# A change to a kernel

A Trainium2 kernel in raw Bass. Each change is traced through the code before it is run; then its result is given, and at the end why.

## The inputs

From the reference program:

~~~python
kernel_name = 'mk_adj_ffn_d1_adj_r2_9b5b9e'
~~~

The reference program's inputs, by name, type and shape:

~~~text
x: float32 [64, 128, 256]
adj: float32 [128, 128]
L0_gnn_w3_w: float32 [256, 512]
L0_gnn_w3_b: float32 [256]
L0_gnn_u3_w: float32 [256, 256]
L0_gnn_u3_b: float32 [256]
L0_gnn_w4_w: float32 [256, 512]
L0_gnn_w4_b: float32 [256]
L0_gnn_w5_w: float32 [256, 512]
L0_gnn_w5_b: float32 [256]
L0_gnn_u5_w: float32 [256, 256]
L0_gnn_u5_b: float32 [256]
L0_ffn_W_fc1: float32 [512, 256]
L0_ffn_b_fc1: float32 [512]
L0_ffn_W_in: float32 [2048, 512]
L0_ffn_conv_w: float32 [1024, 4]
L0_ffn_conv_b: float32 [1024]
L0_ffn_W_xproj: float32 [64, 1024]
L0_ffn_W_dt: float32 [1024, 32]
L0_ffn_b_dt: float32 [1024]
L0_ffn_A_log: float32 [1024, 16]
L0_ffn_D: float32 [1024]
L0_ffn_W_out: float32 [512, 1024]
L0_ffn_W_fc2: float32 [256, 512]
L0_ffn_b_fc2: float32 [256]
~~~

## The kernel

This version passes the check below. Parts that the changes do not touch are left out, as marked.

~~~python
from collections import namedtuple
from contextlib import ExitStack
import concourse.bass as bass
from concourse import mybir
F32 = mybir.dt.float32
BF16 = mybir.dt.bfloat16
ALU = mybir.AluOpType
ACT = mybir.ActivationFunctionType
P = 128
B, L, D = 64, 128, 256
DM, DI, NS, DR = 512, 1024, 16, 32
TAPS = 4
GB = 2
G = B // GB
W = GB * L
F = D // P
M4 = DM // P
C = DI // P
Q = 4
NQ = NS // Q
STEPS = C * NQ
ROUNDS = 3
EPS = 1e-5
CAP = 30.0
GU = 2 + 5 * ROUNDS
PU_X, PU_DT, PU_B, PU_C = C, C + 1, C + 1 + C // 2, C + 1 + C // 2 + NS // 2
PU = PU_C + NS // 2
AT_T0, AT_ROUND, ROUND_STEPS = 2, 3, 8
AT_X1, AT_NORM2, AT_TX = 27, 29, 30
AT_U = 4
AT_X = AT_U + C + 3
AT_DT = AT_X + 2
AT_MIN = AT_DT + C // 2 + 1
AT_EXP, AT_MAX, AT_DU0 = AT_MIN + 1, AT_MIN + 3, AT_MIN + 4
AT_C = STEPS - 1
AT_B = AT_C - NQ
AT_SAVE = 8
AT_GATE7, AT_OUT, AT_ADD = 2, 3, 5
COLS = {}
_n = 0
for _name, _width in (("w3b", F), ("u3b", F), ("w4b", F), ("w5b", F), ("u5b", F), ("bfc1", M4),
# ... lines 42 to 44 left out
NCOLS = _n
Group = namedtuple("Group", "n half par")
def stage_group(j, h, lag):
    par = (h - lag) % 2
    g = Group(2 * j + (h - lag), j + (h - lag - par) // 2, par)
    return None if isinstance(g.n, int) and not 0 <= g.n < G else g
def bodies(eng, body):
    def one(j, h):
        body(*(stage_group(j, h, lag) for lag in range(4)))
    for i in range(4):
        one(i // 2, i % 2)
    with eng.Fori(2, G // 2) as j:
        one(j, 0)
        one(j, 1)
    for i in range(G, G + 3):
        one(i // 2, i % 2)
def wait(eng, sem, value):
    if not isinstance(value, int) or value > 0:
        eng.wait_ge(sem, value)
def build(nc, x, adjT, w3T, w4T, w5T, u3T, u5T, fc1, winT, wxT, wdtT, wout, fc2T, bfc2, cols, out):
    ctx = ExitStack()
    with ctx:
        def sb(name, shape, dt=F32):
            return ctx.enter_context(nc.sbuf_tensor(name, shape, dt))
        def ps(name, shape, dt=F32):
            return ctx.enter_context(nc.psum_tensor(name, shape, dt))
        def sem(name):
            return ctx.enter_context(nc.semaphore(name))
        adj_sb = sb("adj_sb", [P, L])
        w3s = sb("w3s", [P, F, D])
        w43 = sb("w43", [P, F, D])
        w5s = sb("w5s", [P, F, D])
        u3 = sb("u3", [P, F, D])
        u5h = sb("u5h", [P, F, D])
# ... lines 79 to 81 left out
        wf = sb("wf", [P, C, D])
        sel = sb("sel", [96, 2 * NS, P], BF16)
        ident = sb("ident", [P, P])
        par = sb("par", [P, NCOLS])
# ... lines 86 to 97 left out
        h_tok = sb("h_tok", [P, GB, D])
        hT = sb("hT", [P, F, W])
        a_sb = sb("a_sb", [P, F, W])
        tz = sb("tz", [P, F, W])
        tr = sb("tr", [P, F, W])
        hv = sb("hv", [P, F, W])
        x1 = sb("x1", [P, GB, D])
        x1b = sb("x1b", [P, 2, GB, D])
        xnT = sb("xnT", [P, F, W])
# ... lines 107 to 112 left out
        sz2 = sb("sz2", [P, 2, C, W])
        delta = sb("delta", [P, 2, C, W])
        sp = sb("sp", [P, C, W])
# ... lines 116 to 125 left out
        yp = ps("yp", [P, 2, 2, W])
        gb = ps("gb", [P, 2, W])
# ... lines 128 to 144 left out
        rstd_done = sem("rstd_done")
        normed = sem("normed")
        gnn_mm = sem("gnn_mm")
        gnn_read = sem("gnn_read")
# ... lines 149 to 153 left out
        proj_mm = sem("proj_mm")
        proj_read = sem("proj_read")
        conv_step = sem("conv_step")
        uth_done = sem("uth_done")
        u2_done = sem("u2_done")
# ... lines 159 to 167 left out
        delta_done = sem("delta_done")
# ... lines 169 to 175 left out
        summed = sem("summed")
        y_read = sem("y_read")
        y_gated = sem("y_gated")
        out_mm = sem("out_mm")
        out_added = sem("out_added")
        block = ctx.enter_context(nc.Block())
        LOADS = [(adj_sb[:, :], adjT), (par[:, :], cols),
# ... lines 183 to 194 left out
        N_LOAD = 16 * len(LOADS)
        N_CONST = 7
        N_PREP = 16
        N_WIN = F * (2 * DI // 512)
        N_WF = C // 2
        N_FUSED = N_WIN + N_WF + 1
        def col(name, i=0, n=1):
            a = COLS[name][0] + i
            return par[:, a:a + n]
# ... lines 204 to 206 left out
        def _(sp_eng):
            for dst, src in LOADS:
                sp_eng.dma_start(dst, src).then_inc(s_load, 16)
            def body(gn, pr, sc, tl):
                if gn:
                    wait(sp_eng, gnn_read, GU * gn.n - 2 * GU + GU - 1)
                    sp_eng.dma_start(xin[:, gn.par, :, :], x_v[gn.n]).then_inc(x_landed[gn.par], 16)
                if tl:
                    wait(sp_eng, out_added, tl.n + 1)
                    sp_eng.dma_start(out_v[tl.n], x1b[:, tl.par, :, :]).then_inc(out_stored, 16)
            bodies(sp_eng, body)
            sp_eng.wait_ge(out_stored, 16 * G)
        @block.tensor
        def _(pe):
# ... lines 221 to 250 left out
            pe.wait_ge(s_kept, N_FUSED)
            pe.wait_ge(s_const, N_CONST)
            pe.wait_ge(s_prep, N_PREP)
            def gates(pairs, first):
                for fo in range(F):
                    for i, (w, t) in enumerate(pairs):
                        for fi in range(F):
                            last = mm(gb[:, fo, :], w[:, fi, fo * P:(fo + 1) * P], t[:, fi, :],
                                      start=(first and fo == 0 and i == 0 and fi == 0),
                                      stop=(i == len(pairs) - 1 and fi == F - 1), skip_group_check=True)
                return last
            def gnn(g, n):
                def bank(use):
                    wait(pe, gnn_read, GU * g.n + use)
                if n == AT_T0:
                    pe.wait_ge(normed, 2 * g.n + 1)
                    bank(0)
                    for b in range(GB):
                        for f in range(F):
                            last = nc.tensor.transpose(gb[:, f, b * L:(b + 1) * L],
                                                       h_tok[:, b, f * P:(f + 1) * P], ident[:, :])
                    last.then_inc(gnn_mm, 1)
                k, at = divmod(n - AT_ROUND, ROUND_STEPS)
                if 0 <= k < ROUNDS:
                    if at == 0:
                        bank(1 + 5 * k)
                        for f in range(F):
                            for b in range(GB):
                                last = mm(gb[:, f, b * L:(b + 1) * L], h_tok[:, b, f * P:(f + 1) * P],
                                          adj_sb[:, :], start=True, stop=True, skip_group_check=True)
                        last.then_inc(gnn_mm, 1)
                    if at == 1:
                        bank(2 + 5 * k)
                        gates([(w3s, a_sb), (u3, hT)], True).then_inc(gnn_mm, 1)
                    if at == 2:
                        bank(3 + 5 * k)
                        gates([(w43, a_sb)], False).then_inc(gnn_mm, 1)
                    if at == 4:
                        bank(4 + 5 * k)
                        pe.wait_ge(rh_done, ROUNDS * g.n + k + 1)
                        gates([(w5s, a_sb), (u5h, tr)], True).then_inc(gnn_mm, 1)
                    if at == 7:
                        bank(5 + 5 * k)
                        pe.wait_ge(h_new, ROUNDS * g.n + k + 1)
                        gt = gb[:, :, :].rearrange("p a w -> p (a w)")
                        for b in range(GB):
                            for f in range(F):
                                last = nc.tensor.transpose(gt[:, b * D + f * P:b * D + (f + 1) * P],
                                                           hT[:, f, b * L:(b + 1) * L], ident[:, :])
                        last.then_inc(gnn_mm, 1)
                if n == AT_TX:
                    pe.wait_ge(normed, 2 * g.n + 2)
                    bank(GU - 1)
                    for b in range(GB):
                        for f in range(F):
                            last = nc.tensor.transpose(gb[:, f, b * L:(b + 1) * L],
                                                       h_tok[:, b, f * P:(f + 1) * P], ident[:, :])
                    last.then_inc(gnn_mm, 1)
            def proj_bank(g, use):
                wait(pe, proj_read, PU * g.n + use)
            def proj(g, n):
                p, z = divmod(n - AT_U, 2)
                if 0 <= p < C // 2:
                    if n == AT_U:
                        pe.wait_ge(gnn_read, GU * g.n + GU)
                    proj_bank(g, 2 * p + z)
                    for i in range(2):
                        e = (z * C + 2 * p + i) * P
                        for f in range(F):
                            last = mm(pb[:, i, :], win[:, f, e:e + P], xnT[:, f, :],
                                      start=(i == 0 and f == 0), stop=(f == F - 1), skip_group_check=True)
                    last.then_inc(proj_mm, 1)
                if n == AT_X:
                    pe.wait_ge(u2_done, C // 2 * g.n + C // 2)
                    proj_bank(g, PU_X)
                    for c in range(C):
                        last = mm(pb[0:2 * NS + DR, 0, :], wx[:, c, :], u2[:, g.par, c, :],
                                  start=(c == 0), stop=(c == C - 1))
                    last.then_inc(proj_mm, 1)
                p = n - AT_DT
                if 0 <= p < C // 2:
                    pe.wait_ge(dt_done, g.n + 1)
                    proj_bank(g, PU_DT + p)
                    for i in range(2):
                        c = 2 * p + i
                        last = mm(pb[:, i, :], wdt[:, c * P:(c + 1) * P], dt_sb[:, :],
                                  start=(i == 0), stop=True, skip_group_check=True)
                    last.then_inc(proj_mm, 1)
# ... lines 339 to 344 left out
            def rows(sc, pr, n, r):
                if pr and AT_B <= n < AT_C:
                    if n == AT_B and r == 0:
                        pe.wait_ge(split_done, pr.n + 1)
                    spread(pr, PU_B, 0, n - AT_B, r)
                if pr and n == AT_C:
                    spread(pr, PU_C, NS, 0, r)
                if sc and n < NQ - 1:
                    spread(sc, PU_C, NS, n + 1, r)
            def state_sum(g, m):
                c, q = divmod(m, NQ)
                if q == 0:
                    wait(pe, y_read, C * g.n + c - 1)
                    if c == 1:
                        wait(pe, out_added, g.n)
                src = hs if m % 2 else hc
                pe.wait_ge(hc_odd if m % 2 else hc_even, STEPS // 2 * g.n + m // 2 + 1)
                for s in range(Q):
                    last = mm(yp[:, c % 2, 0, :], ident[:, :], src[:, m // 2 % 2, s, :],
                              start=(q == 0 and s == 0), stop=(q == NQ - 1 and s == Q - 1))
                last.then_inc(summed, 1)
            def body(gn, pr, sc, tl):
                for n in range(STEPS):
                    rows(sc, pr, n, 0)
                    if n < 2 and tl:
                        state_sum(tl, STEPS - 2 + n)
                    if n >= 2 and sc:
                        state_sum(sc, n - 2)
                    rows(sc, pr, n, 1)
                    if gn:
                        gnn(gn, n)
                    if pr:
                        proj(pr, n)
                    if n == AT_OUT and tl:
                        pe.wait_ge(y_gated, C * tl.n + C)
                        for b in range(GB):
                            for c in range(C):
                                last = mm(yp[:, 1, b, :], sz2[:, tl.par, c, b * L:(b + 1) * L], wf[:, c, :],
                                          start=(b == 0 and c == 0), stop=(c == C - 1), skip_group_check=True)
                        last.then_inc(out_mm, 1)
            bodies(pe, body)
        @block.scalar
        def _(act):
# ... lines 388 to 406 left out
            def gnn(g, n):
                def filled(use):
                    act.wait_ge(gnn_mm, GU * g.n + use + 1)
                def gate(dst, bias, scale):
                    for fo in range(F):
                        last = fn(dst[:, fo, :], gb[:, fo, :], ACT.Tanh, bias=bias[:, fo:fo + 1], scale=scale)
                    last.then_inc(gnn_read, 1)
                if n == AT_T0:
                    filled(0)
                    fn(hT[:, :, :], gb[:, :, :], ACT.Copy).then_inc(gnn_read, 1)
                k, at = divmod(n - AT_ROUND, ROUND_STEPS)
                if 0 <= k < ROUNDS:
                    if at == 0:
                        filled(1 + 5 * k)
                        fn(a_sb[:, :, :], gb[:, :, :], ACT.Copy).then_inc(gnn_read, 1)
                    if at == 1:
                        filled(2 + 5 * k)
                        gate(tz, bz, 0.5)
                    if at == 2:
                        filled(3 + 5 * k)
                        gate(tr, br, 0.5)
                    if at == 4:
                        filled(4 + 5 * k)
                        gate(hv, bv, 1.0)
                    if at == 7 and k < ROUNDS - 1:
                        filled(5 + 5 * k)
                        fn(h_tok[:, :, :].rearrange("p b d -> p (b d)"),
                           gb[:, :, :].rearrange("p a w -> p (a w)"), ACT.Copy).then_inc(gnn_read, 1)
                if n == AT_TX:
                    filled(GU - 1)
                    fn(xnT[:, :, :], gb[:, :, :], ACT.Copy).then_inc(gnn_read, 1)
            def filled(g, use):
                act.wait_ge(proj_mm, PU * g.n + use + 1)
            def proj(g, n):
                p, odd = divmod(n - AT_U - 1, 2)
                if 0 <= p < C // 2 and not odd:
                    s = p % 2
                    wait(act, u2_done, C // 2 * g.n + p - 1)
                    filled(g, 2 * p)
                    for i in range(2):
                        c = 2 * p + i
                        fn(upad[:, s, i, :, TAPS - 1:TAPS - 1 + L],
                           pb[:, i, :].rearrange("p (b l) -> p b l", b=GB), ACT.Identity, bias=cu[:, c:c + 1])
                        last = fn(cv[:, s, i, :], pb[:, i, :], ACT.Identity, bias=wcu[:, c:c + 1],
                                  scale=col("convw", c * TAPS + TAPS - 1))
                    last.then_inc(proj_read, 1)
                if 0 <= p < C // 2 and odd:
                    wait(act, sz_done, C // 2 * g.n + p)
                    filled(g, 2 * p + 1)
                    for i in range(2):
                        c = 2 * p + i
                        last = fn(zb[:, i, :], pb[:, i, :], ACT.Identity, bias=cu[:, C + c:C + c + 1])
                    last.then_inc(proj_read, 1)
                    act.wait_ge(proj_read, PU * g.n + 2 * p + 2)
                    fn(zth[:, :, :], zb[:, :, :], ACT.Tanh, scale=0.5).then_inc(zth_done, 1)
                p, odd = divmod(n - AT_U - 3, 2)
                if 0 <= p < C // 2 and not odd:
                    act.wait_ge(conv_step, 3 * C * g.n + 6 * p + 6)
                    wait(act, u2_done, C // 2 * g.n + p)
                    fn(uth[:, :, :], cv[:, p % 2, :, :], ACT.Tanh, scale=0.5).then_inc(uth_done, 1)
                if n == AT_X + 1:
                    filled(g, PU_X)
                    fn(dt_sb[:, :], pb[2 * NS:2 * NS + DR, 0, :], ACT.Copy).then_inc(dt_done, 1)
                    fn(split[0:2 * NS, :], pb[0:2 * NS, 0, :], ACT.Copy).then_inc(hi_done, 1)
                if n == AT_X + 2:
                    act.wait_ge(proj_read, PU * g.n + PU_X + 1)
                    fn(split[2 * NS:4 * NS, :], rest[:, :], ACT.Copy)
                    fn(mid[:, :], rest[:, :], ACT.Copy).then_inc(mid_done, 1)
                p = n - AT_DT - 1
                if 0 <= p < C // 2:
                    filled(g, PU_DT + p)
                    for i in range(2):
                        c = 2 * p + i
                        last = fn(delta[:, g.par, c, :], pb[:, i, :], ACT.Identity, bias=col("bdt", c))
                    last.then_inc(proj_read, 1)
                if n == AT_EXP:
                    act.wait_ge(sp_min, g.n + 1)
                    fn(sp[:, :, :], sp[:, :, :], ACT.Exp).then_inc(sp_exp, 1)
                    act.wait_ge(sp_exp, g.n + 1)
                    fn(sp[:, :, :], sp[:, :, :], ACT.Ln, bias=1.0).then_inc(sp_ln, 1)
            def rows(sc, pr, n, r):
                if pr and AT_B <= n < AT_C:
                    q = n - AT_B
                    if r == 0:
                        wait(act, dbu_done, STEPS * pr.n - NQ + q + 1)
                    keep(pr, PU_B, 0, q, r)
                if pr and n == AT_C:
                    c_rows(pr, 0, r)
                if sc and n < NQ - 1:
                    c_rows(sc, n + 1, r)
# ... lines 497 to 503 left out
                fn(bc[:, which, s:s + 2, :], pb[:, :, :], ACT.Copy).then_inc(proj_read, 1)
            def decay(g, n):
                c, q = divmod(n, NQ)
                if n == 0:
                    act.wait_ge(delta_done, g.n + 1)
                if n % 2:
                    wait(act, scanned, STEPS * g.n + n - 1)
                else:
                    wait(act, dA_free, STEPS // 2 * g.n + n // 2)
                src = delta[:, g.par, c, :].rearrange("p (b l) -> p b l", b=GB)[:, :, 1:L]
                for i in range(Q):
                    last = fn(dA[:, n % 2, i, :, 1:L], src, ACT.Exp, scale=col("alog", c * NS + Q * q + i))
                last.then_inc(dA_done, 1)
            def body(gn, pr, sc, tl):
                for n in range(STEPS):
                    if n:
                        rows(sc, pr, n - 1, 1)
                    elif sc:
                        c_rows(sc, 0, 1)
                    if gn and n:
                        gnn(gn, n - 1)
                    if sc and n < STEPS - 1:
                        decay(sc, n + 1)
                    if pr and n == STEPS - 1:
                        decay(pr, 0)
                    if pr:
                        proj(pr, n)
                    rows(sc, pr, n, 0)
            bodies(act, body)
        @block.vector
        def _(dve):
# ... lines 535 to 574 left out
            def normalise(dst, src):
                for b in range(GB):
                    last = nc.vector.tensor_scalar(dst[:, b, :], src[:, b, :], mv[:, b, 0:1], rstd[:, b:b + 1],
                                                   ALU.subtract, ALU.mult)
                last.then_inc(normed, 1)
            def gnn(g, n):
                if n == 0:
                    dve.wait_ge(x_landed[g.par], 16 * g.half + 16)
                    norm_stats(xin[:, g.par, :, :], 2 * g.n + 1)
                if n == AT_T0:
                    dve.wait_ge(rstd_done, 2 * g.n + 1)
                    wait(dve, gnn_read, GU * g.n)
                    normalise(h_tok, xin[:, g.par, :, :])
                k, at = divmod(n - AT_ROUND, ROUND_STEPS)
                if 0 <= k < ROUNDS:
                    if at == 3:
                        dve.wait_ge(gnn_read, GU * g.n + 4 + 5 * k)
                        stt(tr[:, :, :], tr[:, :, :], 1.0, hT[:, :, :], ALU.add, ALU.mult).then_inc(rh_done, 1)
                    if at == 6:
                        dve.wait_ge(diff_done, ROUNDS * g.n + k + 1)
                        stt(hv[:, :, :], tz[:, :, :], 1.0, hv[:, :, :], ALU.add, ALU.mult).then_inc(gated, 1)
                        dve.wait_ge(gated, ROUNDS * g.n + k + 1)
                        stt(hT[:, :, :], hv[:, :, :], 0.5, hT[:, :, :], ALU.mult, ALU.add).then_inc(h_new, 1)
                if n == AT_X1:
                    dve.wait_ge(gnn_mm, GU * g.n + GU - 1)
                    wait(dve, x1_saved, g.n)
                    tt(x1[:, :, :].rearrange("p b d -> p (b d)"), gb[:, :, :].rearrange("p a w -> p (a w)"),
                       xin[:, g.par, :, :].rearrange("p b d -> p (b d)"), ALU.add).then_inc(gnn_read, 1)
                    dve.wait_ge(gnn_read, GU * g.n + GU - 1)
                    norm_stats(x1, 2 * g.n + 2)
                if n == AT_NORM2:
                    dve.wait_ge(rstd_done, 2 * g.n + 2)
                    normalise(h_tok, x1)
            def proj(g, n):
                p, odd = divmod(n - AT_U - 2, 2)
                if 0 <= p < C // 2 and not odd:
                    s = p % 2
                    dve.wait_ge(proj_read, PU * g.n + 2 * p + 1)
                    for k in range(TAPS - 1):
                        for i in range(2):
                            c = 2 * p + i
                            if k:
                                dve.wait_ge(conv_step, 3 * C * g.n + 6 * p + 2 * k - 1 + i)
                            acc = cv[:, s, i, :].rearrange("p (b l) -> p b l", b=GB)
                            stt(acc, upad[:, s, i, :, k:k + L], col("convw", c * TAPS + k), acc,
                                ALU.mult, ALU.add).then_inc(conv_step, 1)
                p, odd = divmod(n - AT_U - 3, 2)
                if 0 <= p < C // 2 and not odd:
                    dve.wait_ge(zth_done, C // 2 * g.n + p + 1)
                    if p == 0:
                        wait(dve, out_mm, g.n - 1)
                    stt(sz2[:, g.par, 2 * p:2 * p + 2, :], zth[:, :, :], 1.0, zb[:, :, :], ALU.add, ALU.mult)\
                        .then_inc(sz_done, 1)
                if 0 <= p < C // 2 and odd:
                    dve.wait_ge(uth_done, C // 2 * g.n + p + 1)
                    stt(u2[:, g.par, 2 * p:2 * p + 2, :], uth[:, :, :], 1.0, cv[:, p % 2, :, :],
                        ALU.add, ALU.mult).then_inc(u2_done, 1)
                if n == AT_X + 2:
                    dve.wait_ge(hi_done, g.n + 1)
                    tt(rest[:, :], pb[0:2 * NS, 0, :], split[0:2 * NS, :], ALU.subtract).then_inc(proj_read, 1)
                if n == AT_X + 3:
                    dve.wait_ge(mid_done, g.n + 1)
                    tt(split[4 * NS:6 * NS, :], rest[:, :], mid[:, :], ALU.subtract).then_inc(split_done, 1)
                if n == AT_MIN:
                    dve.wait_ge(proj_read, PU * g.n + PU_B)
                    nc.vector.tensor_scalar(sp[:, :, :], delta[:, g.par, :, :], CAP, None, ALU.min)\
                        .then_inc(sp_min, 1)
                if n == AT_MAX:
                    dve.wait_ge(sp_ln, g.n + 1)
                    tt(delta[:, g.par, :, :], delta[:, g.par, :, :], sp[:, :, :], ALU.max).then_inc(delta_done, 1)
                if n == AT_DU0:
                    dve.wait_ge(delta_done, g.n + 1)
                    wait(dve, dbu_done, STEPS * g.n - NQ)
                    input_scale(g, 0)
            def input_scale(g, c):
                tt(du[:, c % 2, :], delta[:, g.par, c, :], u2[:, g.par, c, :], ALU.mult).then_inc(du_done, 1)
# ... lines 651 to 661 left out
            def times_c(g, n):
                c, q = divmod(n, NQ)
                dve.wait_ge(scanned, STEPS * g.n + n + 1)
                if c == 0:
                    dve.wait_ge(proj_read, PU * g.n + PU_C + Q // 2 * (q + 1))
                wait(dve, summed, STEPS * g.n + n - 3)
                tt(hc[:, n // 2 % 2, :, :].rearrange("p s w -> p (s w)"),
                   dA[:, 0, :, :, :].rearrange("p s b l -> p (s b l)"),
                   bc[:, 1, Q * q:Q * q + Q, :].rearrange("p s w -> p (s w)"), ALU.mult).then_inc(hc_even, 1)
# ... lines 671 to 673 left out
                    .then_inc(dA_free, 1)
            def gate_y(g, c):
                dve.wait_ge(summed, STEPS * g.n + NQ * (c + 1))
                y = u2[:, g.par, c, :]
                stt(y, y, col("dskip", c), yp[:, c % 2, 0, :], ALU.mult, ALU.add)\
                    .then_inc(y_read, 1)
                dve.wait_ge(y_read, C * g.n + c + 1)
                tt(sz2[:, g.par, c, :], y, sz2[:, g.par, c, :], ALU.mult).then_inc(y_gated, 1)
            def body(gn, pr, sc, tl):
                for n in range(STEPS):
                    if sc:
                        scan(sc, n)
                    if gn:
                        gnn(gn, n)
                    if sc and n % 2 == 0:
                        times_c(sc, n)
                    if sc and n % NQ == 1 and n // NQ < C - 1:
                        c = n // NQ + 1
                        if c >= 2:
                            dve.wait_ge(dbu_done, STEPS * sc.n + NQ * (c - 1))
                        input_scale(sc, c)
                    if sc and n >= NQ + 3 and n % NQ == 3:
                        gate_y(sc, n // NQ - 1)
                    if tl and n == AT_GATE7:
                        gate_y(tl, C - 1)
                    if tl and n == AT_ADD:
                        dve.wait_ge(out_mm, tl.n + 1)
                        dve.wait_ge(x1_saved, tl.n + 1)
                        res = x1b[:, tl.par, :, :]
                        tt(res, yp[:, 1, :, :], res, ALU.add).then_inc(out_added, 1)
                    if sc and n % 2 == 0:
                        first_zeros(sc, n)
                    if pr:
                        proj(pr, n)
            bodies(dve, body)
        @block.gpsimd
        def _(pool):
# ... lines 711 to 728 left out
            def gnn(g, n):
                if n == 1:
                    rstd_of(2 * g.n + 1)
                k, at = divmod(n - AT_ROUND, ROUND_STEPS)
                if 0 <= k < ROUNDS and at == 5:
                    pool.wait_ge(gnn_read, GU * g.n + 5 + 5 * k)
                    tt(hv[:, :, :], hv[:, :, :], hT[:, :, :], ALU.subtract).then_inc(diff_done, 1)
                if n == AT_X1 + 1:
                    rstd_of(2 * g.n + 2)
# ... lines 738 to 746 left out
            def times_c(g, n):
                c, q = divmod(n, NQ)
                pool.wait_ge(scanned, STEPS * g.n + n + 1)
                if c == 0:
                    pool.wait_ge(proj_read, PU * g.n + PU_C + Q // 2 * (q + 1))
                h = hs[:, n // 2 % 2, :, :]
                tt(h, h, bc[:, 1, Q * q:Q * q + Q, :], ALU.mult).then_inc(hc_odd, 1)
            def body(gn, pr, sc, tl):
                for n in range(STEPS):
                    if gn:
                        gnn(gn, n)
                    if sc and n < STEPS - 1:
                        input_rows(sc, n + 1)
                    if pr and n == STEPS - 1:
                        input_rows(pr, 0)
                    if tl and n == 0:
                        times_c(tl, STEPS - 1)
                    if sc and n and n % 2 == 0:
                        times_c(sc, n - 1)
                    if pr and n == AT_SAVE:
                        pool.wait_ge(gnn_read, GU * pr.n + GU - 1)
                        wait(pool, out_stored, 16 * pr.n - 16)
                        tt(x1b[:, pr.par, :, :], x1[:, :, :],
                           bfc2_sb[:, :].unsqueeze(1).to_broadcast([P, GB, D]), ALU.add).then_inc(x1_saved, 1)
            bodies(pool, body)
def kernel(**inputs):
# ... lines 773 to 796 left out
    args = [nc.dram_tensor(f"in_{k}", v.shape, mybir.dt.from_np(v.dtype), kind="ExternalInput").ap()
            for k, v in arrays.items()]
    args.append(nc.dram_tensor("out_0", (B, L, D), F32, kind="ExternalOutput").ap())
# ... lines 800 to 803 left out
~~~

## The check

Each version is built for the chip and then run in the instruction-level simulator with its race detector on. The run must end, and the outputs must be finite and agree with the reference within bounds. A version can fail by a data race, a semaphore race, a deadlock, NaN or inf, wrong values, a read of memory that it has not written, or a refusal by the build. The simulator fills memory that was never written with NaN and refuses most reads of bytes that still belong to an earlier tile.

## Change 1, to the kernel above

~~~diff
--- before.py
+++ after.py
@@ -23,19 +23,26 @@
 EPS = 1e-5
 CAP = 30.0
 GU = 2 + 5 * ROUNDS
-PU_X, PU_DT, PU_B, PU_C = C, C + 1, C + 1 + C // 2, C + 1 + C // 2 + NS // 2
-PU = PU_C + NS // 2
-AT_T0, AT_ROUND, ROUND_STEPS = 2, 3, 8
-AT_X1, AT_NORM2, AT_TX = 27, 29, 30
-AT_U = 4
-AT_X = AT_U + C + 3
-AT_DT = AT_X + 2
-AT_MIN = AT_DT + C // 2 + 1
-AT_EXP, AT_MAX, AT_DU0 = AT_MIN + 1, AT_MIN + 3, AT_MIN + 4
+AT_T0, AT_ROUND, ROUND_STEPS = 2, 3, 9
+AT_A, AT_ZG, AT_RG, AT_HV, AT_RH, AT_DIFF, AT_T = 0, (1, 2), 3, (4, 5), 4, 7, 8
+AT_X1 = AT_ROUND + ROUNDS * ROUND_STEPS
+AT_U = (3, 6, 10, 12)
+AT_Z = (11, 15, 24, 26)
+AT_X = (16, 17)
+AT_DT = (19, 20, 21, 22)
+AT_MIN, AT_EXP, AT_LN, AT_MAX, AT_DU0 = 23, 24, 26, (27, 28), 29
 AT_C = STEPS - 1
 AT_B = AT_C - NQ
-AT_SAVE = 8
-AT_GATE7, AT_OUT, AT_ADD = 2, 3, 5
+AT_SAVE = 13
+AT_GATE7 = 2
+AT_OUT = tuple(range(2, 2 + 2 * NQ))
+AT_ADD = (7, 12)
+PROJ_ORDER = sorted(AT_U + AT_Z + AT_X[:1] + AT_DT)
+PU_U, PU_Z, PU_DT = ([PROJ_ORDER.index(n) for n in at] for at in (AT_U, AT_Z, AT_DT))
+PU_X = PROJ_ORDER.index(AT_X[0])
+PU_B = len(PROJ_ORDER)
+PU_C = PU_B + NS // 2
+PU = PU_C + NS // 2
 COLS = {}
 _n = 0
 for _name, _width in (("w3b", F), ("u3b", F), ("w4b", F), ("w5b", F), ("u5b", F), ("bfc1", M4),
@@ -212,7 +219,7 @@
                     wait(sp_eng, gnn_read, GU * gn.n - 2 * GU + GU - 1)
                     sp_eng.dma_start(xin[:, gn.par, :, :], x_v[gn.n]).then_inc(x_landed[gn.par], 16)
                 if tl:
-                    wait(sp_eng, out_added, tl.n + 1)
+                    wait(sp_eng, out_added, GB * (tl.n + 1))
                     sp_eng.dma_start(out_v[tl.n], x1b[:, tl.par, :, :]).then_inc(out_stored, 16)
             bodies(sp_eng, body)
             sp_eng.wait_ge(out_stored, 16 * G)
@@ -251,13 +258,13 @@
             pe.wait_ge(s_kept, N_FUSED)
             pe.wait_ge(s_const, N_CONST)
             pe.wait_ge(s_prep, N_PREP)
-            def gates(pairs, first):
+            def gates(pairs, first, final=True):
                 for fo in range(F):
                     for i, (w, t) in enumerate(pairs):
                         for fi in range(F):
                             last = mm(gb[:, fo, :], w[:, fi, fo * P:(fo + 1) * P], t[:, fi, :],
                                       start=(first and fo == 0 and i == 0 and fi == 0),
-                                      stop=(i == len(pairs) - 1 and fi == F - 1), skip_group_check=True)
+                                      stop=(final and i == len(pairs) - 1 and fi == F - 1), skip_group_check=True)
                 return last
             def gnn(g, n):
                 def bank(use):
@@ -272,24 +279,28 @@
                     last.then_inc(gnn_mm, 1)
                 k, at = divmod(n - AT_ROUND, ROUND_STEPS)
                 if 0 <= k < ROUNDS:
-                    if at == 0:
+                    if at == AT_A:
                         bank(1 + 5 * k)
                         for f in range(F):
                             for b in range(GB):
                                 last = mm(gb[:, f, b * L:(b + 1) * L], h_tok[:, b, f * P:(f + 1) * P],
                                           adj_sb[:, :], start=True, stop=True, skip_group_check=True)
                         last.then_inc(gnn_mm, 1)
-                    if at == 1:
+                    if at == AT_ZG[0]:
                         bank(2 + 5 * k)
-                        gates([(w3s, a_sb), (u3, hT)], True).then_inc(gnn_mm, 1)
-                    if at == 2:
+                        gates([(w3s, a_sb)], True, False)
+                    if at == AT_ZG[1]:
+                        gates([(u3, hT)], False).then_inc(gnn_mm, 1)
+                    if at == AT_RG:
                         bank(3 + 5 * k)
                         gates([(w43, a_sb)], False).then_inc(gnn_mm, 1)
-                    if at == 4:
+                    if at == AT_HV[0]:
                         bank(4 + 5 * k)
+                        gates([(w5s, a_sb)], True, False)
+                    if at == AT_HV[1]:
                         pe.wait_ge(rh_done, ROUNDS * g.n + k + 1)
-                        gates([(w5s, a_sb), (u5h, tr)], True).then_inc(gnn_mm, 1)
-                    if at == 7:
+                        gates([(u5h, tr)], False).then_inc(gnn_mm, 1)
+                    if at == AT_T:
                         bank(5 + 5 * k)
                         pe.wait_ge(h_new, ROUNDS * g.n + k + 1)
                         gt = gb[:, :, :].rearrange("p a w -> p (a w)")
@@ -298,39 +309,42 @@
                                 last = nc.tensor.transpose(gt[:, b * D + f * P:b * D + (f + 1) * P],
                                                            hT[:, f, b * L:(b + 1) * L], ident[:, :])
                         last.then_inc(gnn_mm, 1)
-                if n == AT_TX:
-                    pe.wait_ge(normed, 2 * g.n + 2)
-                    bank(GU - 1)
-                    for b in range(GB):
-                        for f in range(F):
-                            last = nc.tensor.transpose(gb[:, f, b * L:(b + 1) * L],
-                                                       h_tok[:, b, f * P:(f + 1) * P], ident[:, :])
-                    last.then_inc(gnn_mm, 1)
+            def norm2_turned(g):
+                pe.wait_ge(normed, 2 * g.n + 2)
+                pe.wait_ge(gnn_read, GU * g.n + GU - 1)
+                for b in range(GB):
+                    for f in range(F):
+                        last = nc.tensor.transpose(gb[:, f, b * L:(b + 1) * L],
+                                                   h_tok[:, b, f * P:(f + 1) * P], ident[:, :])
+                last.then_inc(gnn_mm, 1)
             def proj_bank(g, use):
                 wait(pe, proj_read, PU * g.n + use)
             def proj(g, n):
-                p, z = divmod(n - AT_U, 2)
-                if 0 <= p < C // 2:
-                    if n == AT_U:
+                if n in AT_U or n in AT_Z:
+                    if n == AT_U[0]:
                         pe.wait_ge(gnn_read, GU * g.n + GU)
-                    proj_bank(g, 2 * p + z)
+                    proj_bank(g, PROJ_ORDER.index(n))
+                    first = 2 * AT_U.index(n) if n in AT_U else C + 2 * AT_Z.index(n)
                     for i in range(2):
-                        e = (z * C + 2 * p + i) * P
+                        e = (first + i) * P
                         for f in range(F):
                             last = mm(pb[:, i, :], win[:, f, e:e + P], xnT[:, f, :],
                                       start=(i == 0 and f == 0), stop=(f == F - 1), skip_group_check=True)
                     last.then_inc(proj_mm, 1)
-                if n == AT_X:
-                    pe.wait_ge(u2_done, C // 2 * g.n + C // 2)
-                    proj_bank(g, PU_X)
-                    for c in range(C):
+                if n in AT_X:
+                    half = AT_X.index(n)
+                    pe.wait_ge(u2_done, C // 2 * g.n + C // 4 * (half + 1))
+                    if half == 0:
+                        proj_bank(g, PU_X)
+                    for c in range(half * C // 2, (half + 1) * C // 2):
                         last = mm(pb[0:2 * NS + DR, 0, :], wx[:, c, :], u2[:, g.par, c, :],
                                   start=(c == 0), stop=(c == C - 1))
-                    last.then_inc(proj_mm, 1)
-                p = n - AT_DT
-                if 0 <= p < C // 2:
+                    if half:
+                        last.then_inc(proj_mm, 1)
+                if n in AT_DT:
                     pe.wait_ge(dt_done, g.n + 1)
-                    proj_bank(g, PU_DT + p)
+                    p = AT_DT.index(n)
+                    proj_bank(g, PU_DT[p])
                     for i in range(2):
                         c = 2 * p + i
                         last = mm(pb[:, i, :], wdt[:, c * P:(c + 1) * P], dt_sb[:, :],
@@ -355,14 +369,27 @@
                 c, q = divmod(m, NQ)
                 if q == 0:
                     wait(pe, y_read, C * g.n + c - 1)
-                    if c == 1:
-                        wait(pe, out_added, g.n)
+                    if GB <= c < 2 * GB:
+                        wait(pe, out_added, GB * g.n - 2 * GB + c + 1)
                 src = hs if m % 2 else hc
                 pe.wait_ge(hc_odd if m % 2 else hc_even, STEPS // 2 * g.n + m // 2 + 1)
                 for s in range(Q):
                     last = mm(yp[:, c % 2, 0, :], ident[:, :], src[:, m // 2 % 2, s, :],
                               start=(q == 0 and s == 0), stop=(q == NQ - 1 and s == Q - 1))
                 last.then_inc(summed, 1)
+            def out_part(g, part, alone):
+                b, c0 = divmod(part * GB * C // len(AT_OUT), C)
+                if alone and c0 == 0 and b == 0:
+                    pe.wait_ge(y_read, C * g.n + C - 1)
+                if alone and c0 == 0 and b == 1:
+                    pe.wait_ge(y_read, C * g.n + C)
+                for c in range(c0, c0 + GB * C // len(AT_OUT)):
+                    if b == 0:
+                        pe.wait_ge(y_gated, C * g.n + c + 1)
+                    last = mm(yp[:, b, 1, :], sz2[:, g.par, c, b * L:(b + 1) * L], wf[:, c, :],
+                              start=(alone and c == 0), stop=(c == C - 1), skip_group_check=True)
+                if c == C - 1:
+                    last.then_inc(out_mm, 1)
             def body(gn, pr, sc, tl):
                 for n in range(STEPS):
                     rows(sc, pr, n, 0)
@@ -371,17 +398,14 @@
                     if n >= 2 and sc:
                         state_sum(sc, n - 2)
                     rows(sc, pr, n, 1)
+                    if pr and n == 0:
+                        norm2_turned(pr)
                     if gn:
                         gnn(gn, n)
                     if pr:
                         proj(pr, n)
-                    if n == AT_OUT and tl:
-                        pe.wait_ge(y_gated, C * tl.n + C)
-                        for b in range(GB):
-                            for c in range(C):
-                                last = mm(yp[:, 1, b, :], sz2[:, tl.par, c, b * L:(b + 1) * L], wf[:, c, :],
-                                          start=(b == 0 and c == 0), stop=(c == C - 1), skip_group_check=True)
-                        last.then_inc(out_mm, 1)
+                    if tl and n in AT_OUT:
+                        out_part(tl, AT_OUT.index(n), not sc)
             bodies(pe, body)
         @block.scalar
         def _(act):
@@ -416,33 +440,33 @@
                     fn(hT[:, :, :], gb[:, :, :], ACT.Copy).then_inc(gnn_read, 1)
                 k, at = divmod(n - AT_ROUND, ROUND_STEPS)
                 if 0 <= k < ROUNDS:
-                    if at == 0:
+                    if at == AT_A:
                         filled(1 + 5 * k)
                         fn(a_sb[:, :, :], gb[:, :, :], ACT.Copy).then_inc(gnn_read, 1)
-                    if at == 1:
+                    if at == AT_ZG[1]:
                         filled(2 + 5 * k)
                         gate(tz, bz, 0.5)
-                    if at == 2:
+                    if at == AT_RG:
                         filled(3 + 5 * k)
                         gate(tr, br, 0.5)
-                    if at == 4:
+                    if at == AT_HV[1]:
                         filled(4 + 5 * k)
                         gate(hv, bv, 1.0)
-                    if at == 7 and k < ROUNDS - 1:
+                    if at == AT_T and k < ROUNDS - 1:
                         filled(5 + 5 * k)
                         fn(h_tok[:, :, :].rearrange("p b d -> p (b d)"),
                            gb[:, :, :].rearrange("p a w -> p (a w)"), ACT.Copy).then_inc(gnn_read, 1)
-                if n == AT_TX:
-                    filled(GU - 1)
-                    fn(xnT[:, :, :], gb[:, :, :], ACT.Copy).then_inc(gnn_read, 1)
+            def norm2_kept(g):
+                act.wait_ge(gnn_mm, GU * g.n + GU)
+                fn(xnT[:, :, :], gb[:, :, :], ACT.Copy).then_inc(gnn_read, 1)
             def filled(g, use):
                 act.wait_ge(proj_mm, PU * g.n + use + 1)
             def proj(g, n):
-                p, odd = divmod(n - AT_U - 1, 2)
-                if 0 <= p < C // 2 and not odd:
+                if n - 1 in AT_U:
+                    p = AT_U.index(n - 1)
                     s = p % 2
                     wait(act, u2_done, C // 2 * g.n + p - 1)
-                    filled(g, 2 * p)
+                    filled(g, PU_U[p])
                     for i in range(2):
                         c = 2 * p + i
                         fn(upad[:, s, i, :, TAPS - 1:TAPS - 1 + L],
@@ -450,31 +474,32 @@
                         last = fn(cv[:, s, i, :], pb[:, i, :], ACT.Identity, bias=wcu[:, c:c + 1],
                                   scale=col("convw", c * TAPS + TAPS - 1))
                     last.then_inc(proj_read, 1)
-                if 0 <= p < C // 2 and odd:
+                if n - 1 in AT_Z:
+                    p = AT_Z.index(n - 1)
                     wait(act, sz_done, C // 2 * g.n + p)
-                    filled(g, 2 * p + 1)
+                    filled(g, PU_Z[p])
                     for i in range(2):
                         c = 2 * p + i
                         last = fn(zb[:, i, :], pb[:, i, :], ACT.Identity, bias=cu[:, C + c:C + c + 1])
                     last.then_inc(proj_read, 1)
-                    act.wait_ge(proj_read, PU * g.n + 2 * p + 2)
+                    act.wait_ge(proj_read, PU * g.n + PU_Z[p] + 1)
                     fn(zth[:, :, :], zb[:, :, :], ACT.Tanh, scale=0.5).then_inc(zth_done, 1)
-                p, odd = divmod(n - AT_U - 3, 2)
-                if 0 <= p < C // 2 and not odd:
+                if n - 3 in AT_U:
+                    p = AT_U.index(n - 3)
                     act.wait_ge(conv_step, 3 * C * g.n + 6 * p + 6)
                     wait(act, u2_done, C // 2 * g.n + p)
                     fn(uth[:, :, :], cv[:, p % 2, :, :], ACT.Tanh, scale=0.5).then_inc(uth_done, 1)
-                if n == AT_X + 1:
+                if n == AT_X[1] + 1:
                     filled(g, PU_X)
                     fn(dt_sb[:, :], pb[2 * NS:2 * NS + DR, 0, :], ACT.Copy).then_inc(dt_done, 1)
                     fn(split[0:2 * NS, :], pb[0:2 * NS, 0, :], ACT.Copy).then_inc(hi_done, 1)
-                if n == AT_X + 2:
+                if n == AT_X[1] + 2:
                     act.wait_ge(proj_read, PU * g.n + PU_X + 1)
                     fn(split[2 * NS:4 * NS, :], rest[:, :], ACT.Copy)
                     fn(mid[:, :], rest[:, :], ACT.Copy).then_inc(mid_done, 1)
-                p = n - AT_DT - 1
-                if 0 <= p < C // 2:
-                    filled(g, PU_DT + p)
+                if n - 1 in AT_DT:
+                    p = AT_DT.index(n - 1)
+                    filled(g, PU_DT[p])
                     for i in range(2):
                         c = 2 * p + i
                         last = fn(delta[:, g.par, c, :], pb[:, i, :], ACT.Identity, bias=col("bdt", c))
@@ -482,6 +507,7 @@
                 if n == AT_EXP:
                     act.wait_ge(sp_min, g.n + 1)
                     fn(sp[:, :, :], sp[:, :, :], ACT.Exp).then_inc(sp_exp, 1)
+                if n == AT_LN:
                     act.wait_ge(sp_exp, g.n + 1)
                     fn(sp[:, :, :], sp[:, :, :], ACT.Ln, bias=1.0).then_inc(sp_ln, 1)
             def rows(sc, pr, n, r):
@@ -504,8 +530,8 @@
                 fn(bc[:, which, s:s + 2, :], pb[:, :, :], ACT.Copy).then_inc(proj_read, 1)
             def decay(g, n):
                 c, q = divmod(n, NQ)
-                if n == 0:
-                    act.wait_ge(delta_done, g.n + 1)
+                if n % (STEPS // 2) == 0:
+                    act.wait_ge(delta_done, 2 * g.n + 2 * n // STEPS + 1)
                 if n % 2:
                     wait(act, scanned, STEPS * g.n + n - 1)
                 else:
@@ -520,12 +546,14 @@
                         rows(sc, pr, n - 1, 1)
                     elif sc:
                         c_rows(sc, 0, 1)
-                    if gn and n:
-                        gnn(gn, n - 1)
                     if sc and n < STEPS - 1:
                         decay(sc, n + 1)
                     if pr and n == STEPS - 1:
                         decay(pr, 0)
+                    if pr and n == 1:
+                        norm2_kept(pr)
+                    if gn and n:
+                        gnn(gn, n - 1)
                     if pr:
                         proj(pr, n)
                     rows(sc, pr, n, 0)
@@ -587,10 +615,10 @@
                     normalise(h_tok, xin[:, g.par, :, :])
                 k, at = divmod(n - AT_ROUND, ROUND_STEPS)
                 if 0 <= k < ROUNDS:
-                    if at == 3:
+                    if at == AT_RH:
                         dve.wait_ge(gnn_read, GU * g.n + 4 + 5 * k)
                         stt(tr[:, :, :], tr[:, :, :], 1.0, hT[:, :, :], ALU.add, ALU.mult).then_inc(rh_done, 1)
-                    if at == 6:
+                    if at == AT_T:
                         dve.wait_ge(diff_done, ROUNDS * g.n + k + 1)
                         stt(hv[:, :, :], tz[:, :, :], 1.0, hv[:, :, :], ALU.add, ALU.mult).then_inc(gated, 1)
                         dve.wait_ge(gated, ROUNDS * g.n + k + 1)
@@ -602,14 +630,11 @@
                        xin[:, g.par, :, :].rearrange("p b d -> p (b d)"), ALU.add).then_inc(gnn_read, 1)
                     dve.wait_ge(gnn_read, GU * g.n + GU - 1)
                     norm_stats(x1, 2 * g.n + 2)
-                if n == AT_NORM2:
-                    dve.wait_ge(rstd_done, 2 * g.n + 2)
-                    normalise(h_tok, x1)
             def proj(g, n):
-                p, odd = divmod(n - AT_U - 2, 2)
-                if 0 <= p < C // 2 and not odd:
+                if n - 2 in AT_U:
+                    p = AT_U.index(n - 2)
                     s = p % 2
-                    dve.wait_ge(proj_read, PU * g.n + 2 * p + 1)
+                    dve.wait_ge(proj_read, PU * g.n + PU_U[p] + 1)
                     for k in range(TAPS - 1):
                         for i in range(2):
                             c = 2 * p + i
@@ -618,32 +643,36 @@
                             acc = cv[:, s, i, :].rearrange("p (b l) -> p b l", b=GB)
                             stt(acc, upad[:, s, i, :, k:k + L], col("convw", c * TAPS + k), acc,
                                 ALU.mult, ALU.add).then_inc(conv_step, 1)
-                p, odd = divmod(n - AT_U - 3, 2)
-                if 0 <= p < C // 2 and not odd:
+                if n - 2 in AT_Z:
+                    p = AT_Z.index(n - 2)
                     dve.wait_ge(zth_done, C // 2 * g.n + p + 1)
                     if p == 0:
-                        wait(dve, out_mm, g.n - 1)
+                        wait(dve, out_mm, GB * (g.n - 1))
                     stt(sz2[:, g.par, 2 * p:2 * p + 2, :], zth[:, :, :], 1.0, zb[:, :, :], ALU.add, ALU.mult)\
                         .then_inc(sz_done, 1)
-                if 0 <= p < C // 2 and odd:
+                if n - 4 in AT_U:
+                    p = AT_U.index(n - 4)
                     dve.wait_ge(uth_done, C // 2 * g.n + p + 1)
                     stt(u2[:, g.par, 2 * p:2 * p + 2, :], uth[:, :, :], 1.0, cv[:, p % 2, :, :],
                         ALU.add, ALU.mult).then_inc(u2_done, 1)
-                if n == AT_X + 2:
+                if n == AT_X[1] + 2:
                     dve.wait_ge(hi_done, g.n + 1)
                     tt(rest[:, :], pb[0:2 * NS, 0, :], split[0:2 * NS, :], ALU.subtract).then_inc(proj_read, 1)
-                if n == AT_X + 3:
+                if n == AT_X[1] + 3:
                     dve.wait_ge(mid_done, g.n + 1)
                     tt(split[4 * NS:6 * NS, :], rest[:, :], mid[:, :], ALU.subtract).then_inc(split_done, 1)
                 if n == AT_MIN:
-                    dve.wait_ge(proj_read, PU * g.n + PU_B)
+                    dve.wait_ge(proj_read, PU * g.n + PU_DT[-1] + 1)
                     nc.vector.tensor_scalar(sp[:, :, :], delta[:, g.par, :, :], CAP, None, ALU.min)\
                         .then_inc(sp_min, 1)
-                if n == AT_MAX:
+                if n in AT_MAX:
+                    half = AT_MAX.index(n)
                     dve.wait_ge(sp_ln, g.n + 1)
-                    tt(delta[:, g.par, :, :], delta[:, g.par, :, :], sp[:, :, :], ALU.max).then_inc(delta_done, 1)
+                    cs = slice(half * C // 2, (half + 1) * C // 2)
+                    tt(delta[:, g.par, cs, :], delta[:, g.par, cs, :], sp[:, cs, :], ALU.max)\
+                        .then_inc(delta_done, 1)
                 if n == AT_DU0:
-                    dve.wait_ge(delta_done, g.n + 1)
+                    dve.wait_ge(delta_done, 2 * g.n + 1)
                     wait(dve, dbu_done, STEPS * g.n - NQ)
                     input_scale(g, 0)
             def input_scale(g, c):
@@ -674,6 +703,8 @@
                     .then_inc(dA_free, 1)
             def gate_y(g, c):
                 dve.wait_ge(summed, STEPS * g.n + NQ * (c + 1))
+                if c < GB:
+                    wait(dve, out_mm, GB * g.n - GB + c + 1)
                 y = u2[:, g.par, c, :]
                 stt(y, y, col("dskip", c), yp[:, c % 2, 0, :], ALU.mult, ALU.add)\
                     .then_inc(y_read, 1)
@@ -683,12 +714,17 @@
                 for n in range(STEPS):
                     if sc:
                         scan(sc, n)
+                    if pr and n == 0:
+                        dve.wait_ge(rstd_done, 2 * pr.n + 2)
+                        normalise(h_tok, x1)
                     if gn:
                         gnn(gn, n)
                     if sc and n % 2 == 0:
                         times_c(sc, n)
                     if sc and n % NQ == 1 and n // NQ < C - 1:
                         c = n // NQ + 1
+                        if c == C // 2:
+                            dve.wait_ge(delta_done, 2 * sc.n + 2)
                         if c >= 2:
                             dve.wait_ge(dbu_done, STEPS * sc.n + NQ * (c - 1))
                         input_scale(sc, c)
@@ -696,11 +732,12 @@
                         gate_y(sc, n // NQ - 1)
                     if tl and n == AT_GATE7:
                         gate_y(tl, C - 1)
-                    if tl and n == AT_ADD:
-                        dve.wait_ge(out_mm, tl.n + 1)
+                    if tl and n in AT_ADD:
+                        b = AT_ADD.index(n)
+                        dve.wait_ge(out_mm, GB * tl.n + b + 1)
                         dve.wait_ge(x1_saved, tl.n + 1)
-                        res = x1b[:, tl.par, :, :]
-                        tt(res, yp[:, 1, :, :], res, ALU.add).then_inc(out_added, 1)
+                        res = x1b[:, tl.par, b, :]
+                        tt(res, yp[:, b, 1, :], res, ALU.add).then_inc(out_added, 1)
                     if sc and n % 2 == 0:
                         first_zeros(sc, n)
                     if pr:
@@ -730,7 +767,7 @@
                 if n == 1:
                     rstd_of(2 * g.n + 1)
                 k, at = divmod(n - AT_ROUND, ROUND_STEPS)
-                if 0 <= k < ROUNDS and at == 5:
+                if 0 <= k < ROUNDS and at == AT_DIFF:
                     pool.wait_ge(gnn_read, GU * g.n + 5 + 5 * k)
                     tt(hv[:, :, :], hv[:, :, :], hT[:, :, :], ALU.subtract).then_inc(diff_done, 1)
                 if n == AT_X1 + 1:
@@ -753,8 +790,6 @@
                 tt(h, h, bc[:, 1, Q * q:Q * q + Q, :], ALU.mult).then_inc(hc_odd, 1)
             def body(gn, pr, sc, tl):
                 for n in range(STEPS):
-                    if gn:
-                        gnn(gn, n)
                     if sc and n < STEPS - 1:
                         input_rows(sc, n + 1)
                     if pr and n == STEPS - 1:
@@ -763,6 +798,8 @@
                         times_c(tl, STEPS - 1)
                     if sc and n and n % 2 == 0:
                         times_c(sc, n - 1)
+                    if gn:
+                        gnn(gn, n)
                     if pr and n == AT_SAVE:
                         pool.wait_ge(gnn_read, GU * pr.n + GU - 1)
                         wait(pool, out_stored, 16 * pr.n - 16)
~~~

### Trace

1. The diff in order.
 - Constants: a round takes 9 steps, AT_X1 becomes 30, projection steps become tuples, and PU indices come from PROJ_ORDER.
 - SP: the store waits on `out_added` at GB per group.
 - PE: gates are split in bank gb, norm2 moves to step 0 of the next body, U/Z/X/DT are rescheduled in pb, and `state_sum` has new waits. `out_part` writes `yp[:, b, 1, :]` over steps 2..9.
 - ACT: new steps, decay before gnn, `norm2_kept`, and Exp and Ln split.
 - DVE: normalise at step 0, `delta_done` twice per group, `gate_y` waits on `out_mm`, and the add is halved.
 - Pool: gnn comes after input_rows and times_c, and the save is at step 13.
 - Left out, hence not judged: c_rows, first_zeros, input_rows, keep, norm_stats, rstd_of, scan, spread, stage_group.

2. Projection numbering. STEPS = 32. Sorted steps are 3,6,10,11,12,15,16,19,20,21,22,24,26. So PU_U = 0,1,2,4, PU_Z = 3,5,11,12, PU_X = 6, PU_DT = 7..10, PU_B = 13, PU_C = 21 and PU = 29. The C rows of sc end on PE at step 2 (`n < NQ - 1`), before pr's first use at step 3. On ACT the last C row is at the start of step 3 and the first U read at step 4. PE, ACT and the DVE read at PU_X therefore count in the same order. Each use waits for all earlier reads, so increments of `proj_read` from two engines never overlap.

3. Do the U buffers hold? ACT writes cv at 4,7,11,13; DVE convolves at 5,8,12,14; ACT runs tanh at 6,9,13,15; DVE forms u2 at 7,10,14,16. For p=3, ACT step 13 waits `u2_done` 4g+2, given at DVE 10. Its tanh at 15 waits 4g+3, given at DVE 14. The `conv_step` wait of 24g+24 is given at DVE 14. All are earlier steps. For z, ACT steps 12,16,25,27 meet DVE 13,17,26,28, and zb is guarded by `sz_done`.

4. X in halves: PE step 16 needs `u2_done` 4g+2 and step 17 needs 4g+4 (DVE 16). No other pb use falls between them, since PROJ_ORDER gives X one entry and the next is 19. `start` stands at c=0 and `stop` at c=7. ACT 18 copies, DVE 19 subtracts after `hi_done`, ACT 19 waits `proj_read` 29g+7, and DVE 20 finishes. DVE 19 needs only decay 19, issued at ACT 18, so there is no cycle.

5. xnT is now read by Z at steps 24 and 26. Can the next `norm2_kept` overwrite it early? It waits `gnn_mm` GU*g+GU, posted by transposes that PE issues at the next body's step 0. The Trainium skill's TensorE page states that matmuls complete in program order, so the Z matmuls are finished.

6. Delta: ACT reads DT at 20..23, and index 10 gives `proj_read` 29g+11, the value MIN waits for at 23. Exp 24, Ln 26, max 27 and 28. `2 * n // STEPS` is 0 at n=0 and 1 at n=16, giving waits 2g+1 and 2g+2. Step 16 is c=4, the first channel of half 1. DVE takes 2g+2 at `c == C // 2`. DU0 at 29 uses c=0 under 2g+1. Every reader of a half is covered.

7. GNN counts: T0 gives 1, rounds 0 and 1 give 10, and round 2 gives four, so 15. The x1 add makes 16 and xnT 17 = GU. The last transpose is on PE at 29, x1 on DVE at 30, rstd on Pool at 31, and normalise at step 0 of the next body. `norm2_turned` waits for 16 reads, and T0 of gn waits for 17 per earlier group. h_tok is rewritten at DVE 2 under `gnn_read` GU*g, after the xnT copy.

8. Split gates: gb is 2*256*4 = 2048 bytes, one bank. The first w3s matmul with `start` clears the bank's bits, fo=1 overwrites, and u3 accumulates on both. R adds w43 onto that sum, as it did. HV starts again, after `bank(4 + 5 * k)`. The u5h part waits `rh_done` and alone increments `gnn_mm`, so ACT cannot see half a sum.

9. ACT now runs decay before gnn. Is there a cycle with RH? DVE step s waits for the R read, done at ACT step s. Before it, decay(s+1) waits `scanned` s when s+1 is odd, or `dA_free` (s+1)/2 when even. Both look like DVE step s-1 or earlier, though the increment's definition is partly left out. At s=16 (round 1, at=4), decay 17 needs 16 scans, finished at DVE 15. At T, DVE s waits Pool s-1, which waits the hv read at ACT s-2. Pool's moved gnn stands behind input_rows, whose waits are unseen, and times_c, which waits `scanned` n, a past step. No printed cycle arises.

10. The shared yp banks. `yp[:, b, :, :]` is 2 KiB, so bank b holds state sums for c%2=b in half 0 and output b in half 1. With sc present, `state_sum(sc, 0)` starts bank 0 at step 2, then part 0 writes half 1 without `start`. Its bits are clear, so it overwrites. The Trainium skill's PSUM page names this idiom: `first_mm` only on the first matmul issued there, with disjoint columns. Parts 0..3 run at 2..5, while c=0 does. Bank 1 starts at step 6 with c=1, and parts 4..7 run at 6..9. The next start in bank 0 is at step 10, after the sum is complete. Alone (the last body), each b starts itself at c=0, under `y_read` C*g+C-1 and then C*g+C.

11. Can a reader collide in those banks? gate_y for c=0 at DVE 7 waits `out_mm` 2g-1, which is tl=g-1's b=0; c=1 waits 2g. The add of b=0 at 7 waits 2*tl+1. The next bank-0 writer, c=2, waits `out_added` 2g-4+3 = 2g-1 and `y_read` 8g+1. c=3 waits 2g. gate_y(tl, 7) reads bank 1 at DVE 2, and PE enters bank 1 at step 6 after `y_read` 8g. For g=0 the `out_mm` and `out_added` values are -1 or 0 and are skipped; no tail exists then.

12. Could group checking object to the interleaving? state_sum has no `skip_group_check`. Its start at step 2 or 6 comes when the previous output sum in that bank has stopped, and the output matmuls skip the check. How the checker treats its later matmuls is not stated by the Trainium skill, so this leaves some doubt.

13. Output path: part covers two channels, and `y_gated` 8g+8 is needed at PE 5, given at DVE 2. DVE adds at 7 and 12, SP stores after 2(tl+1), and Pool saves at 13 under `out_stored` 16*(pr-1), which includes tl, the user of the same x1b slot. sz2 of that parity is rewritten at DVE 13 after `out_mm` 2(g-1), so all of tl is read. Shapes [P,256] agree.

14. mv and rstd: normalise for pr now comes directly before norm_stats for gn. Normalise waited for the rstd; the later overwrite is on the same engine, and a wait that orders it after these reads would stand in norm_stats.

15. Weighing: no fault was found. The riskiest new access is the output sum sharing a bank with the state sums; issuing `state_sum` before `out_part`, the `out_added` wait and `wait(dve, out_mm, GB * g.n - GB + c + 1)` close it. The remaining risk is the group checker and the unseen helpers. The forecast is a pass.

Verdict before the run: it passes the check (chance of passing: 82 in 100).

### Result

The version passed the check.

## Why change 1 passed

A near version failed with a data race:

~~~text
PsumBankConflict: PSUM bank conflict (core 0): DVE READ(yp) and the earlier PE WRITE(yp) both use PSUM bank 4, partitions 0-31, and nothing orders them: the earlier instruction is PE instruction #732 and engine DVE is only synchronized with PE instructions through #726.
Prior Instruction I-1084 :  PE Matmult wait:S[y_gated]>=8 out=[dt.float32@yp_set+256:[[1024, 128], [1, 256]]] in=[dt.float32@wf_set+1792:[[2048, 128], [1, 256]], dt.float32@sz2_set+1792:[[4096, 128], [1, 128]]] start_tensor_calc=False stop_tensor_calc=True tile_size=(128, 128) tile_position=(0, 0)  update:S[out_mm]++1
[cut]
~~~

From that version to this one (the hunks that bear on the fault; 7 others are left out):

~~~diff
--- before.py
+++ after.py
@@ -716,4 +704,6 @@
             def gate_y(g, c):
                 dve.wait_ge(summed, STEPS * g.n + NQ * (c + 1))
+                if c < GB:
+                    wait(dve, out_mm, GB * g.n - GB + c + 1)
                 y = u2[:, g.par, c, :]
                 stt(y, y, col("dskip", c), yp[:, c % 2, 0, :], ALU.mult, ALU.add)\
~~~

Bank 0 of `yp` holds the state sum of an even channel in half 0 and the output sum for b=0 in half 1. PE at step 5 issues `state_sum(sc, 3)` and then, through `out_part`, the last b=0 output matmuls of `tl`. `gate_y(sc, 0)` at DVE step 7 waits for `summed` 32g+4, which the state sum posts before those matmuls. The `out_mm` wait of the add stands later in that same step.

The new line `wait(dve, out_mm, GB * g.n - GB + c + 1)` closes this: 2g-1 for c=0 and 2g for c=1, the counts of the two output halves of group g-1.

The near version lacks it. Its message names PE #732: output `yp_set+256`, operands `wf` and `sz2` at +1792 (c=7), wait `y_gated` >= 8, update `out_mm`. That is the b=0 output sum of group 0. The DVE read is likely `gate_y` for group 1, c=0. It is ordered only through #726, likely the last `summed` matmul; four u3 matmuls and two output matmuls make the six up to #732.

The rule in the message is that an unordered PE write and DVE read of one bank conflict. The Trainium skill's PSUM page says the same per bank and quadrant, disjoint columns included, and names a hardware error. The near version on a chip: not run.

The trace in hindsight. The forecast was right. Step 11 decided it: it found the 2g-1 and 2g waits in `gate_y`, the very lines the near version lacks.

False steps. Step 1 lists `stage_group` among the parts left out, but it is printed in full; no later step rests on that. Step 4: "DVE 19 needs only decay 19". DVE step 19 also waits for `hi_done` g+1, given at ACT 18, and in `gate_y(sc, 3)` for `summed` 32g+16, given at PE 17. Both come from earlier steps, so its conclusion stands.

Step 12 left the group checker open; the pass settles that the builder and simulator accept this interleaving. Step 14 leaned on the unseen `norm_stats` and `rstd_of`, steps 4 and 9 on `scan`, and step 9 also on `input_rows`; the run found no race or deadlock there.

To carry over. When two accumulations are moved into separate halves of one PSUM bank, check that each reader of either half waits for the last matmul already issued into that bank, not only for its own sum.
